# A change to a kernel

A Trainium2 kernel in raw Bass. Each change is traced through the code before it is run; then its result is given, and at the end why.

## The inputs

The reference program's inputs, by name, type and shape:

~~~text
x: float32 [1250, 1024]
src: int32 [20000]
dst: int32 [20000]
edge_type_8: int32 [20000]
L0_gnn_weight: float32 [8, 1024, 1024]
L0_gnn_root: float32 [1024, 1024]
L0_gnn_bias: float32 [1024]
L0_gnn_w_gate: float32 [2048, 1024]
L0_gnn_b_gate: float32 [1024]
L1_gnn_W: float32 [1024, 1024]
L1_gnn_b: float32 [1024]
~~~

## The kernel

This version passes the check below. Parts that the changes do not touch are left out, as marked.

~~~python
import concourse.bass as bass
from concourse import mybir
from contextlib import ExitStack
F32 = mybir.dt.float32
F32R = mybir.dt.float32r
F16 = mybir.dt.float16
BF16 = mybir.dt.bfloat16
I32 = mybir.dt.int32
I16 = mybir.dt.int16
ALU = mybir.AluOpType
ACT = mybir.ActivationFunctionType
AXIS_X = mybir.AxisListType.X
P = 128
N, D, R, E = 1250, 1024, 8, 20000
NT = (N + P - 1) // P
NPAD = NT * P
LAST = N - (NT - 1) * P
KT = D // P
HW = 512
EPART, ECOL = 125, E // 125
PAIR = 2 * P
NPAIR = (E + NT * (PAIR - 1)) // PAIR
ETILES = 2 * NPAIR
NKEY = NT * R
# ... lines 25 to 27 left out
UNITS_Y = 2 * R
TILES_BODY = 2 * NT
SUBSTEPS = 2 * TILES_BODY
YROWS = R * NPAD
NCOL = NPAD // 2
# ... lines 33 to 45 left out
def one_each(eng, at, step, last=None):
    body, s0 = at
    with eng.Fori(body, body + 2) as i:
        for n in range(SUBSTEPS):
            step(i, s0 + n, [((i - body) * SUBSTEPS + n, n)])
        if last is not None:
            last((i - body) * SUBSTEPS + (SUBSTEPS - 1), SUBSTEPS - 1)
# ... lines 53 to 55 left out
    if last is not None:
        last(NPAIR - 1, rest - 1)
def dense(eng, body, step, last=None):
    with eng.Fori(body, body + 2) as i:
        for s in range(SUBSTEPS):
            step(i, s, [((i - body) * DENSE + n, n) for n in DENSE_PAIRS[s]])
        if last is not None:
            last((i - body) * DENSE + (DENSE - 1), DENSE - 1)
# ... lines 64 to 70 left out
class Chain:
    def __init__(self, eng, sem):
        self.eng, self.sem, self.at, self.steps = eng, sem, 0, 0
    def link(self, ins):
        ins.then_inc(self.sem, 1)
        self.at = self.at + 1
        self.steps += 1
        self.eng.wait_ge(self.sem, self.at)
    def enter(self, turn, per_turn):
        self.before, self.steps = self.at, 0
        self.at = turn * per_turn + self.before
    def leave(self, turns, per_turn):
        assert self.steps == per_turn, (self.steps, per_turn)
        self.at = self.before + turns * per_turn
def gnn_resnorm_kernel(nc, x, src, dst, edge_type, w_rel, w_root, b_root, w_gate, b_gate, w_gcn, b_gcn, out):
    def dram(name, shape, dt=F32):
        return nc.dram_tensor(name, shape, dt, kind="Internal").ap()
    y_d = dram("y", ((UNITS_Y + 4) * NPAD, HW))
    agg_d = dram("agg", (NPAD, HW))
    x1_d = dram("x1", (NPAD, D))
    count_d = dram("edge_count", (P, NT * NPAD), I16)
    hhi_d = dram("h_hi", (KT * P, D))
    hlo_d = dram("h_lo", (KT * P, D))
    rec_d = dram("records", (P * ETILES, 4), I32)
    inv_d = dram("inverse_count", (P * NKEY, 1))
    ctx = ExitStack()
    with ctx:
# ... lines 98 to 100 left out
        for name, size in (("xt_hi", KT * NPAD * 4), ("xt_lo", KT * NPAD * 4), ("w_hi", 32 * KB), ("w_lo", 32 * KB),
                           ("work", 28 * KB), ("split_hi", 8 * KB), ("split_lo", 8 * KB), ("raw_w", 4 * KB),
# ... lines 103 to 105 left out
        def place(name, shape, dt, where, skip=0):
            return nc.alloc_sbuf_tensor_at(name, shape, dt, offset=at[where] + skip)
# ... lines 108 to 113 left out
            base += (size + 31) // 32 * 32
            return t
        XHI = place("XHI", [P, KT * NPAD], F32R, "xt_hi")
        XLO = place("XLO", [P, KT * NPAD], F32R, "xt_lo")
        WHI = place("WHI", [P, 2 * KT * HW], F32R, "w_hi")
        WLO = place("WLO", [P, 2 * KT * HW], F32R, "w_lo")
        WORK = place("WORK", [P, 7 * D], F32, "work")
        SPHI = place("SPHI", [P, 2 * D], F32R, "split_hi")
        SPLO = place("SPLO", [P, 2 * D], F32R, "split_lo")
        STAGE = place("STAGE", [P, 2, HW], F32, "stage")
        ONEHOT = place("ONEHOT", [P, 2, 2, P], F32R, "onehot")
        xhi = XHI[:, :].rearrange("p (k n) -> p k n", k=KT)
        xlo = XLO[:, :].rearrange("p (k n) -> p k n", k=KT)
        GCN = 2 * KT * HW
        gcn_hi = XHI[:, 0:GCN].rearrange("p (k n) -> p k n", k=KT)
# ... lines 129 to 135 stand in the diff
        gcn_raw = place("GCNRAW", [P, GCN], F32, "xt_lo")[:, :].rearrange("p (k n) -> p k n", k=KT)
        whi = WHI[:, :].rearrange("p (b k n) -> p b k n", b=2, k=KT)
        wlo = WLO[:, :].rearrange("p (b k n) -> p b k n", b=2, k=KT)
        hhi = WHI[:, :].rearrange("p (s n) -> p s n", s=KT)
        hlo = WLO[:, :].rearrange("p (s n) -> p s n", s=KT)
        sp_hi = SPHI[:, :].rearrange("p (r e n) -> p r e n", r=2, e=2)
        sp_lo = SPLO[:, :].rearrange("p (r e n) -> p r e n", r=2, e=2)
        HST_HI = place("HST_HI", [P, D], F32R, "stage")
        HST_LO = place("HST_LO", [P, D], F32R, "xt_hi", (UT + D) * 4)
        CIN = [place("CIN0", [P, NPAD], I16, "stage"), place("CIN1", [P, NPAD], I16, "raw_w")]
        U = WORK[:, 0:NT * HW].rearrange("p (g n) -> p g n", g=NT)
        COUNT = WORK[:, 0:NT * NPAD // 2].bitcast(I16).rearrange("p (g n) -> p g n", g=NT)
        RAW2 = place("RAW2", [P, 2, HW], F32, "raw_w")
        RAW3 = place("RAW3", [P, 2, HW], F32, "early")
# ... lines 150 to 156 stand in the diff
        GATE = place("GATE", [P, D], F32, "split_hi", 4 * D)[:, :]
        X1 = place("X1", [P, D], F32, "split_lo", 4 * D)[:, :]
        HLAST = place("HLAST", [P, 2, D], F32R, "work")
        res = [WORK[:, (2 + b) * D:(3 + b) * D] for b in range(2)]
        result = [WORK[:, (5 + b) * D:(6 + b) * D] for b in range(2)]
        CHUNK = 16
        KEYHOT = place("KEYHOT", [P, 2, CHUNK, NKEY], F16, "split_hi")
        LOCHOT = place("LOCHOT", [P, 2, CHUNK, P], F16, "split_lo")
        DSTHOT = place("DSTHOT", [P, 4, NCOL], BF16, "split_hi")
        SRCHOT = place("SRCHOT", [P, 4, P], BF16, "split_hi", 4 * NCOL * 2)
        TALLY = place("TALLY", [P, 2, NCOL], I32, "split_lo")
        WORTH = place("WORTH", [P, ETILES], F32, "raw_w")
        PADREC = place("PADREC", [P, ETILES, 4], I32, "split_hi")
        MEMB = WORK[0:EPART, 0:NT * ECOL].rearrange("p (g c) -> p g c", g=NT)
        SCAN = [WORK[0:EPART, (1 + b) * NT * ECOL:(2 + b) * NT * ECOL].rearrange("p (g c) -> p g c", g=NT) for b in range(2)]
        def temp(n, dt=F32):
            return WORK[0:EPART, NT * ECOL + n * ECOL:NT * ECOL + (n + 1) * ECOL].bitcast(dt)
        T_SRC, T_DST, T_TYPE, T_LOC, T_GRP, T_GRPF = temp(0, I32), temp(1, I32), temp(2, I32), temp(3, I32), temp(4, I32), temp(5)
# ... lines 175 to 177 left out
        EARLIER = WORK[0:EPART, 3 * NT * ECOL:3 * NT * ECOL + EPART]
        ONES = WORK[0:EPART, 3 * NT * ECOL + P:3 * NT * ECOL + 2 * P]
        KEY = place("KEY", [EPART, ECOL], F32, "onehot")
        REC = place("REC", [P, ETILES, 4], I32, "records")
        W_EDGE = place("W_EDGE", [P, ETILES], F32, "records", 16 * ETILES)
        RREC = place("RREC", [P, 2, RING, 4], I32, "records", 20 * ETILES)
        IOTA = small("IOTA", [P, P], F16)
        IDENT = small("IDENT", [P, P], F32)
# ... lines 186 to 188 left out
        DINV = small("DINV", [P, NT], F32)
        SRC_LOC = place("SRC_LOC", [P, ETILES], F32, "early")
        CELL = place("CELL", [P, ETILES], F32, "early", 4 * ETILES)
        ADDR = place("ADDR", [EPART, ECOL], I32, "early", 8 * ETILES)
        COLS = place("COLS", [P, NCOL], F16, "early", 8 * ETILES + 4 * ECOL)
        INV = place("INV", [P, NKEY], F32, "early", 8 * ETILES + 4 * ECOL + 2 * NCOL)
# ... lines 195 to 197 left out
        STATS = small("STATS", [P, 2, 6], F32)
# ... lines 199 to 204 left out
        PG = ctx.enter_context(nc.psum_tensor("PG", [P, 4, HW], F32))
        PM = ctx.enter_context(nc.psum_tensor("PM", [P, 4, HW], F32))
        def sem(name):
            return ctx.enter_context(nc.semaphore(name))
# ... lines 209 to 215 left out
        w_split = sem("w_split")
# ... lines 217 to 234 left out
        w_ready = sem("w_ready")
        deg_ready = sem("deg_ready")
        dinv_ready = sem("dinv_ready")
        hot_ready = sem("hot_ready")
        cells_done = sem("cells_done")
        cells_taken = sem("cells_taken")
        cells_added = sem("cells_added")
        count_out = sem("count_out")
        work_clear = sem("work_clear")
        got = [sem(f"got{b}") for b in range(ROWS)]
        msg_hi = sem("msg_hi")
        msg_split = sem("msg_split")
        pair_ready = sem("pair_ready")
        pair_done = sem("pair_done")
        pair_added = sem("pair_added")
# ... lines 250 to 255 stand in the diff
        gate_ready = sem("gate_ready")
        u_ready = sem("u_ready")
        u_turned = sem("u_turned")
        u_hi = sem("u_hi")
        u_split = sem("u_split")
        tanh_done = sem("tanh_done")
        z_done = sem("z_done")
        z_read = sem("z_read")
        x1_ready = sem("x1_ready")
        x1_turned = sem("x1_turned")
        x1_hi = sem("x1_hi")
        x1_split = sem("x1_split")
        x1_out = sem("x1_out")
        var_ready = sem("var_ready")
        rstd_ready = sem("rstd_ready")
        h_done = sem("h_done")
        h_hi = sem("h_hi")
        h_split = sem("h_split")
# ... lines 274 to 279 stand in the diff
        res_in = [sem(f"res_in{b}") for b in range(2)]
        bias1_in = sem("bias1_in")
        out_ready = sem("out_ready")
        out_done = [sem(f"out_done{b}") for b in range(2)]
        passed_pool = sem("passed_pool")
        passed_dve = sem("passed_dve")
        dve_chain = sem("dve_chain")
        pool_chain = sem("pool_chain")
        block = ctx.enter_context(nc.Block())
        def after(eng, s, value):
            if not (isinstance(value, int) and value <= 0):
                eng.wait_ge(s, value)
        @block.sync
        def _(sp):
            def load_w(raw, b, weight, h):
                for c in range(2):
                    rows = weight[c * (D // 2):(c + 1) * (D // 2), h * HW:(h + 1) * HW]
                    sp.dma_start(raw[:, c * (KT // 2):(c + 1) * (KT // 2), :],
                                 rows.rearrange("(k p) n -> p k n", p=P)).then_inc(w_in[b], 16)
            def load_unit(n, b, weight, h):
                sp.wait_ge(gemm_done, (n - 1) * NT)
                load_w(wraw[:, b, :, :], b, weight, h)
            def load_x(t):
                if t >= 2:
                    sp.wait_ge(x_turned, 2 * (t - 1))
                rows = min(P, N - t * P)
                sp.dma_start(XIN[0:rows, t % 2, :], x[t * P:t * P + rows, :]).then_inc(x_in[t % 2], 16)
            def first_unit(k):
                sp.dma_start(wraw[:, 0, k, :], w_rel[0][k * P:(k + 1) * P, 0:HW]).then_inc(w0_in[k], 16)
# ... lines 309 to 314 left out
            for temp_i, a in ((T_SRC, src), (T_DST, dst), (T_TYPE, edge_type)):
                sp.dma_start(temp_i, a.rearrange("(p c) -> p c", p=EPART)).then_inc(edges_in, 16)
# ... lines 317 to 321 left out
            for h in range(2):
                with sp.Fori(1 - h, R // 2) as i:
# ... lines 324 to 326 left out
            for n, (weight, h) in enumerate([(w_root, 0), (w_root, 1), (w_gate[D:2 * D], 0), (w_gate[D:2 * D], 1),
                                             (w_gate[0:D], 0)]):
                load_unit(UNITS_Y + n, n % 2, weight, h)
            root_d, gate_d = (y_d[u * NPAD:(u + 2) * NPAD, :].rearrange("(h n) c -> n h c", h=2) for u in (UNITS_Y, UNITS_Y + 2))
            def load_root(t):
                sp.dma_start(ROOT.rearrange("p (h n) -> p h n", h=2), root_d[bass.ds(t * P, P), :, :]).then_inc(u_in, 16)
            def load_u(t):
                after(sp, u_ready, t)
                sp.dma_start(SUMS, agg_d[bass.ds(t * P, P), :]).then_inc(u_in, 16)
                load_root(t)
            def load_z(t):
                after(sp, x1_ready, t)
                sp.dma_start(GATE.rearrange("p (h n) -> p h n", h=2), gate_d[bass.ds(t * P, P), :, :]).then_inc(z_in, 16)
                if isinstance(t, int) and t == NT - 1:
                    sp.dma_start(XROWS[0:LAST, :], x[t * P:N, :]).then_inc(z_in, 16)
                else:
                    sp.dma_start(XROWS, x[bass.ds(t * P, P), :]).then_inc(z_in, 16)
# ... lines 344 to 353 stand in the diff
            sp.dma_start(BIAS_GATE[:, :], b_gate.partition_broadcast(P)).then_inc(bias_gate_in, 16)
            for b in range(2):
                sp.wait_ge(y_out[b], 16 * (UNITS_Y + 4) * NT // 2)
            load_z(0)
            load_w(gcn_raw[:, :, 0:HW], 0, w_gcn, 0)
            sp.wait_ge(w_split, (UNITS_Y + 6) * KT)
            load_w(gcn_raw[:, :, HW:D], 1, w_gcn, 1)
            load_u(2)
            with sp.Fori(0, NT - 3) as i:
                load_z(i + 1)
                load_u(i + 3)
            load_z(NT - 2)
            load_z(NT - 1)
            sp.wait_ge(z_done, NT)
            for s in range(KT):
                sp.wait_ge(h_out, 32 * (s + 1))
                sp.dma_start(hhi[:, s, :].bitcast(F32), hhi_d[s * P:(s + 1) * P, :]).then_inc(h_in[s], 16)
                sp.dma_start(hlo[:, s, :].bitcast(F32), hlo_d[s * P:(s + 1) * P, :]).then_inc(h_in[s], 16)
            def load_c(d, b):
                after(sp, c_split, d - 1)
                sp.dma_start(CIN[b][:, :], count_d[:, bass.ds(d * NPAD, NPAD)]).then_inc(c_in[b], 16)
# ... lines 375 to 380 stand in the diff
            sp.wait_ge(h_done, NT)
            sp.dma_start(BIAS_GCN[:, :], b_gcn.partition_broadcast(P)).then_inc(bias1_in, 16)
            for b in range(2):
                load_res(b, b)
            with sp.Fori(1, NT // 2) as i:
                for b in range(2):
                    load_c(2 * i + b, b)
                    load_res(2 * i + b, b)
        @block.gpsimd
        def _(pool):
            chain = Chain(pool, pool_chain)
            link = chain.link
            link(nc.gpsimd.memset(IDENT[:, :], 0.0))
            nc.gpsimd.affine_select(out=IDENT[:, :], in_=IDENT[:, :], compare_op=ALU.not_equal, fill=1.0, base=0,
                                    pattern=[[-1, P]], channel_multiplier=1).then_inc(consts, 1)
# ... lines 396 to 399 left out
            link(nc.gpsimd.memset(EARLIER, 1.0))
# ... lines 401 to 406 left out
            link(nc.gpsimd.memset(WGOT[:, :, :], 0.0))
# ... lines 408 to 462 left out
            turns_w = ETILES // (2 * RING)
# ... lines 464 to 475 left out
            for run in range(2):
# ... lines 477 to 479 left out
                def gather_half(i, b, peeled, run=run):
                    if not (peeled and run == 0):
                        after(pool, msg_split, i * (2 * RING) + (run * ETILES + b * RING - RING))
# ... lines 483 to 485 left out
                    for j in range(RING):
                        tile = i * (2 * RING) + (run * ETILES + b * RING + j)
                        after(pool, msg_split, tile - (ROWS - 1))
                        pool.sem_inc(passed_pool, 1)
                        pool.indirect_dma_start(
                            out=raw[j % ROWS], out_offset=None, in_=y_d[0:(run + 1) * YROWS, :],
                            in_offset=bass.IndirectOffsetOnAxis(ap=IDX[:, b, j:j + 1], axis=0),
                            bounds_check=(run + 1) * YROWS - 1, oob_is_err=False).then_inc(got[j % ROWS], 16)
                if run == 0:
                    pool.wait_ge(w_ready, 2 * turns_w)
                for b in range(2):
                    if run == 0 and b == 0:
                        gather_half(0, b, True)
                    else:
                        gather_half(0, b, False)
                with pool.Fori(1, turns_w) as i:
                    for b in range(2):
                        gather_half(i, b, False)
                if run == 0:
                    pool.wait_ge(pair_added, NPAIR + AHEAD)
# ... lines 506 to 513 stand in the diff
            def rstd(t):
                pool.wait_ge(var_ready, t + 1)
                nc.gpsimd.tensor_tensor(RSTD[:, :], VAR[:, :], MINUS_HALF[:, 0:1], ALU.pow).then_inc(rstd_ready, 1)
            add_root(0)
            add_root(1)
            pool.wait_ge(bias_gate_in, 16)
            add_gate(0)
            rstd(0)
            add_root(2)
            with pool.Fori(0, NT - 3) as i:
                add_gate(i + 1)
                rstd(i + 1)
                add_root(i + 3)
            for t in (NT - 2, NT - 1):
                add_gate(t)
                rstd(t)
# ... lines 530 to 534 left out
        def _(pe):
            def turn_x(t):
# ... lines 537 to 539 left out
                for half in range(2):
                    g = 2 * t + half
                    after(pe, x_split, g - 3)
                    for j in range(4):
                        k = 4 * half + j
                        last = pe.transpose(PM[:, g % 4, j * P:(j + 1) * P], XIN[:, t % 2, k * P:(k + 1) * P], IDENT[:, :])
                    last.then_inc(x_turned, 1)
            def gemm(i, jt, b, first_unit=False):
# ... lines 548 to 550 left out
                if b == 0:
                    if t == 0 and not first_unit:
                        pe.wait_ge(w_split, i * (2 * KT) + KT * (j + 1))
# ... lines 554 to 556 left out
                for k in range(4 * b, 4 * b + 4):
                    if first_unit and t == 0:
                        pe.wait_ge(w_split, k + 1)
                    for n, (lhs, rhs) in enumerate(((xhi, whi), (xhi, wlo), (xlo, whi))):
                        last = pe.matmul(PG[:, bank, :], lhs[:, k, t * P:(t + 1) * P], rhs[:, j % 2, k, :],
                                         start=(k == 0 and n == 0), stop=(k == KT - 1 and n == 2))
                if b == 1:
                    last.then_inc(gemm_done, 1)
            def count_pair(pair, n):
                pe.wait_ge(hot_ready, pair + 1)
                pe.wait_ge(cells_taken, pair + (AHEAD - 1))
                for e in range(2):
                    for h in range(2):
                        last = pe.matmul(PM[:, 2 * (n % 2) + h, 0:NCOL // 2], SRCHOT[:, (2 * n + e) % 4, :],
                                         DSTHOT[:, (2 * n + e) % 4, h * (NCOL // 2):(h + 1) * (NCOL // 2)],
                                         start=(e == 0), stop=(e == 1))
                last.then_inc(cells_done, 1)
            def message_pair(pair, n, run):
                pair = pair + run * NPAIR
                pe.wait_ge(pair_ready, pair * 2 + 2)
                pe.wait_ge(msg_split, pair * 2 + 2)
                pe.wait_ge(pair_added, pair - 1 + AHEAD)
                for e in range(2):
                    for a, part in enumerate((sp_hi, sp_lo)):
                        last = pe.matmul(PM[:, n % 2, :], ONEHOT[:, n % 2, e, :], part[:, n % 2, e, :],
                                         start=(e == 0 and a == 0), stop=(e == 1 and a == 1))
                last.then_inc(pair_done, 1)
# ... lines 584 to 593 left out
            for jt in range(TILES_BODY):
# ... lines 595 to 600 left out
                if jt == 14:
# ... lines 602 to 604 left out
                    pe.matmul(PM[:, 1, 0:NT], WORK[0:EPART, 3 * NT * ECOL + P:3 * NT * ECOL + 2 * P], T10[0:EPART, 0, :],
                              start=True, stop=True).then_inc(offsets, 1)
            for jt in range(TILES_BODY):
                gemm(1, jt, 0)
                gemm(1, jt, 1)
                if 1 <= jt <= ECOL // CHUNK:
                    c = jt - 1
                    pe.wait_ge(chunk_ready, c + 1)
                    for e in range(CHUNK):
                        last = pe.matmul(PM[:, 3, 0:NKEY], LOCHOT[0:EPART, c % 2, e, :], KEYHOT[0:EPART, c % 2, e, :],
                                         start=(c == 0 and e == 0), stop=(c == ECOL // CHUNK - 1 and e == CHUNK - 1))
                    last.then_inc(chunk_done, 1)
            plain((2, 0), COUNT_AT, steps(None))
            one_each(pe, COUNT_AT, steps(count_pair))
            plain(phase_end(COUNT_AT), RUN0_AT, steps(None))
            one_each(pe, RUN0_AT, steps(lambda pair, n: message_pair(pair, n, 0)))
            plain(phase_end(RUN0_AT), (RUN1_BODY, 0), steps(None))
            dense(pe, RUN1_BODY, steps(lambda pair, n: message_pair(pair, n, 1)))
            def turn_u(t):
                pe.wait_ge(u_ready, t + 1)
                after(pe, u_split, t)
                for k in range(KT):
                    last = pe.transpose(PM[:, k // 4, (k % 4) * P:(k % 4 + 1) * P], USUM[:, k * P:(k + 1) * P], IDENT[:, :])
                last.then_inc(u_turned, 1)
            def gate(t):
# ... lines 630 to 638 stand in the diff
                last.then_inc(z_done, 1)
            def turn_x1(t):
                pe.wait_ge(x1_ready, t + 1)
                after(pe, x1_split, t)
                for k in range(KT):
                    last = pe.transpose(PM[:, 2 + k // 4, (k % 4) * P:(k % 4 + 1) * P], X1[:, k * P:(k + 1) * P], IDENT[:, :])
                last.then_inc(x1_turned, 1)
            def conv_in(t):
# ... lines 647 to 655 stand in the diff
                last.then_inc(h_done, 1)
            pe.wait_ge(w_split, (UNITS_Y + 5) * KT)
            turn_u(0)
            gate(0)
            turn_u(1)
            gate(1)
            turn_x1(0)
            turn_u(2)
            conv_in(0)
            turn_x1(1)
            with pe.Fori(1, NT - 2) as i:
                gate(i + 1)
                turn_u(i + 2)
                conv_in(i)
                turn_x1(i + 1)
            gate(NT - 1)
            conv_in(NT - 2)
# ... lines 673 to 698 stand in the diff
            with pe.Fori(1, NT // 2) as i:
                for b in range(2):
                    conv(2 * i + b, b, False)
        @block.scalar
        def _(act):
            def x_high(t):
                for half in range(2):
                    g = 2 * t + half
                    act.wait_ge(x_turned, g + 1)
                    nc.scalar.activation(xhi[:, 4 * half:4 * half + 4, t * P:(t + 1) * P],
                                         PM[:, g % 4, :].rearrange("p (k n) -> p k n", k=4), ACT.Copy).then_inc(x_hi, 1)
            def w_high(k, high, raw):
                nc.scalar.activation(high[:, k, :], raw[:, k, :], ACT.Copy).then_inc(w_hi, 1)
            def evac(i, jt):
                q = i * TILES_BODY + jt
# ... lines 714 to 716 left out
                nc.scalar.activation(STAGE[:, b, :], PG[:, jt % 4, :], ACT.Copy).then_inc(evac_done, 1)
# ... lines 718 to 729 left out
            def msg_high(pair, n, run):
                for e in range(2):
                    act.wait_ge(got[(2 * n + e) % ROWS], pair * 4 + (run * NPAIR * 4 + 16 - 4 * (n % 4)))
                    if e == 0:
                        act.wait_ge(pair_done, pair + (run * NPAIR - 1 + AHEAD))
                    act.wait_ge(w_ready, 2 * (ETILES // (2 * RING)))
                    nc.scalar.activation(sp_hi[:, n % 2, e, :], raw[(2 * n + e) % ROWS], ACT.Copy,
# ... lines 737 to 778 left out
            def gate_high():
                act.wait_ge(w_in[1], (UNITS_Y + 6) // 2 * 32)
                for k in range(KT):
                    w_high(k, whi[:, 1, :, :], wraw[:, 1, :, :])
            def gcn_high(h):
                cols = slice(h * HW, (h + 1) * HW)
                act.wait_ge(w_in[h], (UNITS_Y + 7 + h) // 2 * 32)
                for k in range(KT):
                    w_high(k, gcn_hi[:, :, cols], gcn_raw[:, :, cols])
            def u_high(t):
                act.wait_ge(u_turned, t + 1)
                after(act, z_done, t)
                for half in range(2):
                    nc.scalar.activation(ut_hi[:, half * HW:(half + 1) * HW], PM[:, half, :], ACT.Copy).then_inc(u_hi, 1)
            def tanh_u(t):
                act.wait_ge(u_ready, t + 1)
                after(act, x1_ready, t)
                nc.scalar.activation(TANH, USUM, ACT.Tanh).then_inc(tanh_done, 1)
            def h_high(t, d0, d1):
                act.wait_ge(h_done, t + 1)
                act.wait_ge(dinv_ready, 1)
                for half, d_ap in ((0, d0), (1, d1)):
                    nc.scalar.activation(d_ap, PG[:, 2 + half, :], ACT.Copy, scale=DINV[:, bass.ds(t, 1)]).then_inc(h_hi, 1)
# ... lines 802 to 819 left out
            for b in range(2):
                act.wait_ge(y_out[b], 16 * (UNITS_Y + 4) * NT // 2)
            def tile_body(t, staged):
                if t_in(t + 2):
                    u_high(t + 2)
                if staged:
                    after(act, h_out, t * 32)
                    h_high(t, HST_HI[:, 0:HW], HST_HI[:, HW:D])
                else:
                    place_h = HLAST[:, 0, :] if t == NT - 2 else ut_hi
                    h_high(t, place_h[:, 0:HW], place_h[:, HW:D])
# ... lines 831 to 836 left out
            def t_in(t):
                return not isinstance(t, int) or t < NT
# ... lines 839 to 859 left out
        def _(dve):
            chain = Chain(dve, dve_chain)
            link = chain.link
            V = nc.vector
            def x_low(t):
                for half in range(2):
# ... lines 866 to 869 left out
                    V.tensor_tensor(dst_ap, PM[:, g % 4, :].rearrange("p (k n) -> p k n", k=4), hi_ap,
                                    ALU.subtract).then_inc(x_split, 1)
            def w_low(m, k, high, low, raw):
                dve.wait_ge(w_hi, m + 1)
                V.tensor_tensor(low[:, k, :], raw[:, k, :], high[:, k, :].bitcast(F32), ALU.subtract).then_inc(w_split, 1)
# ... lines 875 to 879 left out
            def edge_fields():
                dve.wait_ge(edges_in, 48)
                V.tensor_scalar(T_GRP, T_DST, 7, None, ALU.logical_shift_right)
                link(V.tensor_scalar(T_LOC, T_DST, P - 1, None, ALU.bitwise_and))
                V.tensor_copy(T_GRPF, T_GRP)
                V.tensor_copy(T_LOCF, T_LOC)
                link(V.tensor_copy(REC[0:EPART, 0:ECOL, 2].bitcast(F32), T_LOC))
                link(V.scalar_tensor_tensor(KEY[:, :], T_GRPF, float(R), T_TYPE, ALU.mult, ALU.add))
                V.scalar_tensor_tensor(REC[0:EPART, 0:ECOL, 1], T_LOCF, float(NKEY), KEY[:, :], ALU.mult, ALU.add)
                V.scalar_tensor_tensor(REC[0:EPART, 0:ECOL, 0], T_TYPE, float(NPAD), T_SRC, ALU.mult, ALU.add)
                link(V.tensor_copy(REC[0:EPART, 0:ECOL, 3], T_SRC))
            def membership():
                for g in range(NT):
                    last = V.tensor_scalar(MEMB[:, g, :], T_GRPF, float(g), None, ALU.is_equal)
                link(last)
            def scan_step(n):
# ... lines 896 to 898 left out
                link(V.tensor_tensor(b[:, :, s:ECOL], a[:, :, s:ECOL], a[:, :, 0:ECOL - s], ALU.add))
            SCANS = (ECOL - 1).bit_length()
            PREFIX = SCAN[(SCANS - 1) % 2]
            def group_starts():
                dve.wait_ge(offsets, 1)
                link(V.tensor_scalar(T10I[:, :], PM[:, 1, 0:NT], float(PAIR - 1), None, ALU.add))
                link(V.tensor_scalar(T10I[:, :], T10I[:, :], 8, 8, ALU.logical_shift_right, ALU.logical_shift_left))
                link(V.tensor_copy(T10[:, 1, :], T10I[:, :]))
                link(V.memset(T10[:, 2, 0:1], 0.0))
                for g in range(1, NT):
                    link(V.tensor_tensor(T10[:, 2, g:g + 1], T10[:, 2, g - 1:g], T10[:, 1, g - 1:g], ALU.add))
                link(V.scalar_tensor_tensor(T10[0:EPART, 3, :], PM[0:EPART, 0, 0:NT], -1.0, T10[0:EPART, 2, :], ALU.add, ALU.add))
            def positions_a():
                link(V.tensor_tensor(PREFIX, PREFIX, T10[0:EPART, 3, :].unsqueeze(2).to_broadcast([EPART, NT, ECOL]), ALU.add))
                link(V.tensor_tensor(PREFIX, PREFIX, MEMB, ALU.mult))
            def positions_b():
                link(V.tensor_reduce(O_POS, PREFIX.rearrange("p g c -> p c g"), AXIS_X, ALU.add))
                link(V.tensor_copy(O_POSI, O_POS))
                V.tensor_scalar(O_LANE, O_POSI, P - 1, None, ALU.bitwise_and)
                link(V.tensor_scalar(O_TILE, O_POSI, 7, None, ALU.logical_shift_right))
                V.scalar_tensor_tensor(ADDR[:, :], O_LANE, float(ETILES), O_TILE, ALU.mult, ALU.add).then_inc(pos_ready, 1)
            def pair_groups():
                dve.wait_ge(consts, 7)
                link(V.memset(PAIRSUM[:, 0, :], 0.0))
                for g in range(1, NT):
                    link(V.scalar_tensor_tensor(PAIRSUM[:, 0, :], PAIRSUM[:, 1, :], T10[0:1, 2, g:g + 1], PAIRSUM[:, 0, :],
                                                ALU.is_ge, ALU.add))
                link(V.tensor_copy(GROUP[:, :], PAIRSUM[:, 0, :]))
            def sort_step(n):
                if n == 0:
                    edge_fields()
                elif n == 1:
                    membership()
                elif n - 2 < SCANS:
                    scan_step(n - 2)
                elif n == SCANS + 2:
                    V.tensor_copy(T10[0:EPART, 0, :], PREFIX[:, :, ECOL - 1]).then_inc(rows_total, 1)
                elif n == 15:
                    group_starts()
                elif n == 16:
                    positions_a()
                elif n == 17:
                    positions_b()
                elif n == 18:
# ... lines 943 to 953 left out
            def inverse_counts():
                dve.wait_ge(chunk_done, ECOL // CHUNK)
                link(V.tensor_scalar(INV[:, :], PM[:, 3, 0:NKEY], 1.0, None, ALU.max))
                V.reciprocal(INV[:, :], INV[:, :]).then_inc(inv_ready, 1)
                link(V.tensor_reduce(DEG[:, :], PM[:, 3, 0:NKEY].rearrange("p (g r) -> p g r", g=NT), AXIS_X, ALU.add))
                V.tensor_scalar(DEG[:, :], DEG[:, :], 1.0, None, ALU.add).then_inc(deg_ready, 1)
            def count_setup():
                dve.wait_ge(sorted_in, 16)
                t_loc = WORK[:, 0:ETILES].bitcast(I32)
                t_grp = WORK[:, ETILES:2 * ETILES].bitcast(I32)
                V.tensor_scalar(t_loc, REC[:, :, 3], P - 1, None, ALU.bitwise_and)
                link(V.tensor_scalar(t_grp, REC[:, :, 3], 7, None, ALU.logical_shift_right))
                V.tensor_copy(SRC_LOC[:, :], t_loc)
                t_dst = WORK[:, 2 * ETILES:3 * ETILES].bitcast(I32)
                t_half = WORK[:, 3 * ETILES:4 * ETILES].bitcast(I32)
                t_odd = WORK[:, 4 * ETILES:5 * ETILES].bitcast(I32)
                link(V.tensor_copy(t_dst, REC[:, :, 2].bitcast(F32)))
                V.tensor_scalar(t_half, t_dst, 1, None, ALU.arith_shift_right)
                link(V.tensor_scalar(t_odd, t_dst, 1, None, ALU.bitwise_and))
                V.tensor_scalar(WORTH[:, :], t_odd, float(HIGH_CELL - 1), 1.0, ALU.mult, ALU.add)
                link(V.scalar_tensor_tensor(CELL[:, :], t_grp, float(P // 2), t_half, ALU.mult, ALU.add))
                link(V.memset(WORK[:, 0:NT * NPAD // 2].bitcast(I32), 0))
                for g in range(NT):
                    last = V.tensor_copy(COUNT[:, g, g * P:(g + 1) * P], IDENT[:, :])
                link(last)
            def count_hot(pair, n):
                dve.wait_ge(cells_done, pair + (AHEAD - 1))
                for e in range(2):
# ... lines 982 to 984 left out
                    last = V.tensor_scalar(DSTHOT[:, s, :], COLS[:, :], CELL[:, tile], WORTH[:, tile], ALU.is_equal, ALU.mult)
                last.then_inc(hot_ready, 1)
            def group_of(pair):
                return dve.value_load(GROUP[0:1, bass.ds(pair, 1)], min_val=0, max_val=NT - 1)
            def count_add(pair, n):
# ... lines 990 to 992 left out
                V.tensor_tensor(acc, acc, TALLY[:, n % 2, :].bitcast(I16), ALU.add).then_inc(cells_added, 1)
                dve.wait_ge(cells_added, pair + 1 + AHEAD)
            def msg_low(pair, n, run):
# ... lines 996 to 998 left out
                for e in range(2):
                    dve.wait_ge(msg_hi, pair * 2 + (2 * run * NPAIR + e + 1))
                    V.scalar_tensor_tensor(sp_lo[:, n % 2, e, :], raw[(2 * n + e) % ROWS], W_EDGE[:, bass.ds(pair * 2 + e, 1)],
                                           sp_hi[:, n % 2, e, :].bitcast(F32), ALU.mult, ALU.subtract).then_inc(msg_split, 1)
            def msg_add(pair, n, run):
# ... lines 1004 to 1006 left out
                V.tensor_tensor(acc, acc, PM[:, n % 2, :], ALU.add).then_inc(pair_added, 1)
                dve.wait_ge(pair_added, pair + (run * NPAIR + 1 + AHEAD))
            def steps(prepare, add):
                def step(i, s, pairs):
                    i, s = normal(i, s)
                    for pair, n in pairs:
                        prepare(pair, n)
                        if n > 0:
                            add(pair - 1, n - 1)
# ... lines 1016 to 1045 left out
            V.memset(WORK[:, 0:NT * HW], 0.0).then_inc(work_clear, 1)
            dve.wait_ge(work_clear, 1)
            plain(phase_end(COUNT_AT), RUN0_AT, nothing)
            def add0(pair, n):
                msg_add(pair, n, 0)
            def add1(pair, n):
                msg_add(pair, n, 1)
            one_each(dve, RUN0_AT, steps(lambda pair, n: msg_low(pair, n, 0), add0), add0)
            dve.wait_ge(agg_out, 16)
            V.tensor_scalar(REC[:, :, 0], REC[:, :, 0], float(YROWS), None, ALU.add)
            V.memset(WORK[:, 0:NT * HW], 0.0).then_inc(work_clear, 1)
            dve.wait_ge(work_clear, 2)
            plain(phase_end(RUN0_AT), (RUN1_BODY, 0), nothing)
            dense(dve, RUN1_BODY, steps(lambda pair, n: msg_low(pair, n, 1), add1), add1)
            def gate_low():
                for k in range(KT):
                    w_low((UNITS_Y + 5) * KT + k, k, whi[:, 1, :, :], wlo[:, 1, :, :], wraw[:, 1, :, :])
            def gcn_low(h):
                cols = slice(h * HW, (h + 1) * HW)
# ... lines 1065 to 1071 stand in the diff
            def make_u(t):
                dve.wait_ge(root_ready, t + 1)
                after(dve, u_turned, t)
                after(dve, tanh_done, t)
                V.tensor_tensor(USUM[:, 0:HW], SUMS, ROOT[:, 0:HW], ALU.add)
                V.tensor_tensor(USUM[:, HW:D], U[:, bass.ds(t, 1), :].rearrange("p a n -> p (a n)"), ROOT[:, HW:D],
                                ALU.add).then_inc(u_ready, 1)
            def u_low(t):
                dve.wait_ge(u_hi, t * 2 + 2)
                V.tensor_tensor(ut_lo[:, 0:HW], PM[:, 0, :], ut_hi[:, 0:HW].bitcast(F32), ALU.subtract)
                V.tensor_tensor(ut_lo[:, HW:D], PM[:, 1, :], ut_hi[:, HW:D].bitcast(F32), ALU.subtract).then_inc(u_split, 1)
            def norm(y, ready, t):
                for h in range(2):
                    last = V.bn_stats(STATS[:, h, :], y[:, h * HW:(h + 1) * HW])
                link(last)
                dve.sem_inc(passed_dve, 1)
                link(V.bn_aggr(MV[:, :], STATS[:, :, :].rearrange("p a b -> p (a b)")))
                V.tensor_scalar(VAR[:, :], MV[:, 1:2], EPS, None, ALU.add).then_inc(var_ready, 1)
                dve.wait_ge(rstd_ready, t + 1)
                V.tensor_scalar(y, y, MV[:, 0:1], RSTD[:, 0:1], ALU.subtract, ALU.mult).then_inc(ready, 1)
            def make_x1(t):
                dve.wait_ge(tanh_done, t + 1)
                dve.wait_ge(gate_ready, t + 1)
                V.tensor_tensor(TANH, TANH, XROWS, ALU.subtract)
                dve.wait_ge(z_done, t + 1)
                V.tensor_tensor(GATE[:, 0:HW], PG[:, 0, :], GATE[:, 0:HW], ALU.add)
                V.tensor_tensor(GATE[:, HW:D], PG[:, 1, :], GATE[:, HW:D], ALU.add).then_inc(z_read, 1)
# ... lines 1099 to 1101 left out
                link(V.tensor_tensor(GATE, GATE, TANH, ALU.mult))
                link(V.scalar_tensor_tensor(X1, XROWS, 2.0, GATE, ALU.mult, ALU.add))
                norm(X1, x1_ready, t)
            def h_low(t, high, low):
                dve.wait_ge(h_hi, t * 2 + 2)
                sc = DINV[:, bass.ds(t, 1)]
                V.scalar_tensor_tensor(low[:, 0:HW], PG[:, 2, :], sc, high[:, 0:HW].bitcast(F32), ALU.mult, ALU.subtract)
                V.scalar_tensor_tensor(low[:, HW:D], PG[:, 3, :], sc, high[:, HW:D].bitcast(F32), ALU.mult,
                                       ALU.subtract).then_inc(h_split, 1)
            def x1_low(t):
                dve.wait_ge(x1_hi, t * 2 + 2)
                V.tensor_tensor(SPLO[:, 0:HW], PM[:, 2, :], SPHI[:, 0:HW].bitcast(F32), ALU.subtract)
                V.tensor_tensor(SPLO[:, HW:D], PM[:, 3, :], SPHI[:, HW:D].bitcast(F32), ALU.subtract).then_inc(x1_split, 1)
# ... lines 1115 to 1122 left out
            gcn_low(0)
            x1_low(0)
            gcn_low(1)
            with dve.Fori(0, NT - 3) as i:
                chain.enter(i, X1_STEPS)
                u_low(i + 2)
                make_x1(i + 1)
                h_low(i, HST_HI[:, :], HST_LO[:, :])
                x1_low(i + 1)
                make_u(i + 3)
            chain.leave(NT - 3, X1_STEPS)
            u_low(NT - 1)
            make_x1(NT - 2)
            h_low(NT - 3, HST_HI[:, :], HST_LO[:, :])
            x1_low(NT - 2)
# ... lines 1138 to 1151 stand in the diff
                after(dve, out_done[b], (d - b) * 8)
                for h in range(2):
                    last = V.scalar_tensor_tensor(y[:, h * HW:(h + 1) * HW], PG[:, 2 * b + h, :], DINV[:, bass.ds(d, 1)],
                                                  BIAS_GCN[:, h * HW:(h + 1) * HW], ALU.mult, ALU.add)
                last.then_inc(conv_read, 1)
                dve.wait_ge(conv_read, d + 1)
# ... lines 1158 to 1164 stand in the diff
            def two_tiles(i):
                counts_split(2 * i + 2, 0)
                finish(2 * i + 1, 1)
                counts_split(2 * i + 3, 1)
# ... lines 1169 to 1177 stand in the diff
_OUTS = [((N, D), 'float32')]
def kernel(**inputs):
    import numpy as _np
    import concourse.bacc as _bacc
    from concourse import mybir as _mybir
    from concourse.bass_utils import run_bass_kernel_spmd as _run
    nc = _bacc.Bacc("TRN2", target_bir_lowering=False, num_devices=1)
    arrays, args = {}, []
    for name in _INS:
        a = _np.ascontiguousarray(inputs[name])
        arrays[f"in_{name}_dram"] = a
        args.append(nc.dram_tensor(f"in_{name}_dram", a.shape, _mybir.dt.from_np(a.dtype), kind="ExternalInput").ap())
    for i, (shape, dtype) in enumerate(_OUTS):
        dt = _mybir.dt.from_np(_np.dtype(dtype))
        args.append(nc.dram_tensor(f"out_{i}_dram", shape, dt, kind="ExternalOutput").ap())
# ... lines 1193 to 1195 left out
~~~

## The check

Each version is built for the chip and then run in the instruction-level simulator with its race detector on. The run must end, and the outputs must be finite and agree with the reference within bounds. A version can fail by a data race, a semaphore race, a deadlock, NaN or inf, wrong values, a read of memory that it has not written, or a refusal by the build. The simulator fills memory that was never written with NaN and refuses most reads of bytes that still belong to an earlier tile. The race detector takes semaphore waits and drains, with what follows from them, as order. Queue order serves between TensorE's matmuls and transposes, except in the row-tile case below; on another engine it does not order a compute instruction's write after an earlier compute instruction's read, whatever the distance. It also counts as data races, when nothing orders them, two engines on one PSUM bank and 32-partition quadrant, reads included; two matmuls from different row tiles of one tiling mode into one bank and quadrant; and two Pool instructions in which different Q7 cores both read or both write the same 16 partitions, the cores being counted from each operand's start partition. A wait on an engine's compute instruction covers its earlier compute instructions. Most reads of SBUF or PSUM bytes last written under another tensor's name are refused, padding included.

## Change 1, to the kernel above

~~~diff
--- before.py
+++ after.py
@@ -129,7 +129,6 @@
         gcn_lo = XLO[:, 0:GCN].rearrange("p (k n) -> p k n", k=KT)
         UT = GCN
         ut_hi, ut_lo = XHI[:, UT:UT + D], XLO[:, UT:UT + D]
-        BIAS_ROOT = place("BIAS_ROOT", [P, D], F32, "raw_w")
         BIAS_GATE = place("BIAS_GATE", [P, D], F32, "xt_lo", (UT + D) * 4)
         BIAS_GCN = place("BIAS_GCN", [P, D], F32, "xt_hi", 4 * NPAD * 4)
         wraw = place("WRAW", [P, 2 * KT * HW], F32, "w_lo")[:, :].rearrange("p (b k n) -> p b k n", b=2, k=KT)
@@ -150,7 +149,8 @@
         raw = [WORK[:, 5 * D + r * HW:5 * D + (r + 1) * HW] for r in range(4)] + [RAW2[:, 0, :], RAW2[:, 1, :], RAW3[:, 0, :], RAW3[:, 1, :]]
         ROWS = len(raw)
         XIN = WORK[:, 5 * D:7 * D].rearrange("p (r n) -> p r n", r=2)
-        USUM, ROOT = WORK[:, 5 * D:6 * D], WORK[:, 6 * D:7 * D]
+        BIAS_ROOT, ROOT = WORK[:, 5 * D:6 * D], WORK[:, 6 * D:7 * D]
+        USUM = place("USUM", [P, D], F32, "raw_w")[:, :]
         SUMS = place("SUMS", [P, HW], F32, "onehot")[:, :]
         XROWS = place("XROWS", [P, D], F32, "records")[:, :]
         TANH = place("TANH", [P, D], F32, "early")[:, :]
@@ -250,6 +250,7 @@
         agg_out = sem("agg_out")
         bias_in = sem("bias_in")
         bias_gate_in = sem("bias_gate_in")
+        sums0_in = sem("sums0_in")
         u_in = sem("u_in")
         z_in = sem("z_in")
         root_ready = sem("root_ready")
@@ -274,6 +275,7 @@
         h_out = sem("h_out")
         h_in = [sem(f"h_in{s}") for s in range(KT)]
         c_in = [sem(f"c_in{b}") for b in range(2)]
+        c_high = sem("c_high")
         c_split = sem("c_split")
         conv_done = sem("conv_done")
         conv_read = sem("conv_read")
@@ -344,10 +346,12 @@
             for b in range(2):
                 sp.wait_ge(y_out[b], 16 * (UNITS_Y + 2) * NT // 2)
             sp.wait_ge(agg_out, 16)
-            sp.wait_ge(msg_split, 2 * ETILES)
+            sp.wait_ge(msg_split, 2 * ETILES - (ROWS - 2))
+            sp.dma_start(BIAS_ROOT, b_root.partition_broadcast(P)).then_inc(bias_in, 16)
+            sp.wait_ge(msg_split, 2 * ETILES - (ROWS - 4))
             load_root(0)
-            sp.dma_start(BIAS_ROOT[:, :], b_root.partition_broadcast(P)).then_inc(bias_in, 16)
-            sp.dma_start(USUM[:, 0:HW], agg_d[0:P, :]).then_inc(u_in, 16)
+            sp.wait_ge(msg_split, 2 * ETILES - (ROWS - 6))
+            sp.dma_start(USUM[:, 0:HW], agg_d[0:P, :]).then_inc(sums0_in, 16)
             load_unit(UNITS_Y + 5, 1, w_gate[0:D], 1)
             load_u(1)
             sp.wait_ge(gemm_done, (UNITS_Y + 4) * NT)
@@ -375,6 +379,7 @@
             def load_res(d, b):
                 after(sp, out_ready, d - 1)
                 sp.dma_start(res[b], x1_d[bass.ds(d * P, P), :]).then_inc(res_in[b], 16)
+            sp.wait_ge(tanh_done, NT)
             for b in range(2):
                 load_c(b, b)
             sp.wait_ge(x1_out, 16 * NT)
@@ -506,8 +511,8 @@
                     pool.dma_start(agg_d[0:NPAD, :].rearrange("(g p) n -> p g n", p=P), U).then_inc(agg_out, 16)
             pool.wait_ge(bias_in, 16)
             def add_root(t):
-                pool.wait_ge(u_in, t * 32 + 32)
-                nc.gpsimd.tensor_tensor(ROOT, ROOT, BIAS_ROOT[:, :], ALU.add).then_inc(root_ready, 1)
+                pool.wait_ge(u_in, t * 32 + 16)
+                nc.gpsimd.tensor_tensor(ROOT, ROOT, BIAS_ROOT, ALU.add).then_inc(root_ready, 1)
             def add_gate(t):
                 pool.wait_ge(z_in, t * 32 + 32)
                 nc.gpsimd.tensor_tensor(GATE, GATE, BIAS_GATE[:, :], ALU.add).then_inc(gate_ready, 1)
@@ -630,9 +635,9 @@
                 pe.wait_ge(u_split, t + 1)
                 after(pe, z_read, t)
                 for h in range(2):
-                    if h == 1 and isinstance(t, int) and t == 0:
-                        pe.wait_ge(w_split, (UNITS_Y + 6) * KT)
                     for k in range(KT):
+                        if h == 1 and isinstance(t, int) and t == 0:
+                            pe.wait_ge(w_split, (UNITS_Y + 5) * KT + k + 1)
                         for n, (lhs, rhs) in enumerate(((ut_hi, whi), (ut_hi, wlo), (ut_lo, whi))):
                             last = pe.matmul(PG[:, h, :], lhs[:, k * P:(k + 1) * P], rhs[:, h, k, :],
                                              start=(k == 0 and n == 0), stop=(k == KT - 1 and n == 2))
@@ -647,9 +652,9 @@
                 pe.wait_ge(x1_split, t + 1)
                 after(pe, h_split, t)
                 for h in range(2):
-                    if isinstance(t, int) and t == 0:
-                        pe.wait_ge(w_split, (UNITS_Y + 7 + h) * KT)
                     for k in range(KT):
+                        if isinstance(t, int) and t == 0:
+                            pe.wait_ge(w_split, (UNITS_Y + 6 + h) * KT + k + 1)
                         for n, (lhs, rhs) in enumerate(((SPHI, gcn_hi), (SPHI, gcn_lo), (SPLO, gcn_hi))):
                             last = pe.matmul(PG[:, 2 + h, :], lhs[:, k * P:(k + 1) * P], rhs[:, k, h * HW:(h + 1) * HW],
                                              start=(k == 0 and n == 0), stop=(k == KT - 1 and n == 2))
@@ -673,26 +678,27 @@
             turn_x1(NT - 1)
             conv_in(NT - 1)
             def conv(d, b, first):
-                pe.wait_ge(c_split, d + 1)
+                pe.wait_ge(c_high, d + 1)
                 after(pe, conv_read, d - 1)
-                order = [KT, KT + 1] + list(range(KT))
-                for at_s, s in enumerate(order):
+                order = [KT] + list(range(KT)) + [KT + 1]
+                def h_parts(s):
+                    if s < KT:
+                        return hhi[:, s, :], hlo[:, s, :]
+                    return (HLAST[:, 0, :], HLAST[:, 1, :]) if s == KT else (ut_hi, ut_lo)
+                for s in order:
                     if first and s < KT:
                         pe.wait_ge(h_in[s], 32)
                     if first and s >= KT:
                         pe.wait_ge(h_split, s + 1)
-                    c_hi = XHI[:, b * NPAD + s * P:b * NPAD + (s + 1) * P]
-                    c_lo = XLO[:, b * NPAD + s * P:b * NPAD + (s + 1) * P]
-                    if s < KT:
-                        r_hi, r_lo = hhi[:, s, :], hlo[:, s, :]
-                    elif s == KT:
-                        r_hi, r_lo = HLAST[:, 0, :], HLAST[:, 1, :]
-                    else:
-                        r_hi, r_lo = ut_hi, ut_lo
-                    for n, (lhs, rhs) in enumerate(((c_hi, r_hi), (c_hi, r_lo), (c_lo, r_hi))):
+                    for n, part in enumerate(h_parts(s)):
                         for h in range(2):
-                            last = pe.matmul(PG[:, 2 * b + h, :], lhs, rhs[:, h * HW:(h + 1) * HW],
-                                             start=(at_s == 0 and n == 0), stop=(at_s == NT - 1 and n == 2))
+                            pe.matmul(PG[:, 2 * b + h, :], XHI[:, b * NPAD + s * P:b * NPAD + (s + 1) * P], part[:, h * HW:(h + 1) * HW],
+                                      start=(s == order[0] and n == 0), stop=False)
+                pe.wait_ge(c_split, d + 1)
+                for s in order:
+                    for h in range(2):
+                        last = pe.matmul(PG[:, 2 * b + h, :], XLO[:, b * NPAD + s * P:b * NPAD + (s + 1) * P],
+                                         h_parts(s)[0][:, h * HW:(h + 1) * HW], start=False, stop=(s == order[-1]))
                 last.then_inc(conv_done, 1)
             for b in range(2):
                 conv(b, b, b == 0)
@@ -1065,7 +1071,7 @@
                 for k in range(KT):
                     w_low((UNITS_Y + 6 + h) * KT + k, k, gcn_hi[:, :, cols], gcn_lo[:, :, cols], gcn_raw[:, :, cols])
             def make_first_u():
-                dve.wait_ge(u_in, 32)
+                dve.wait_ge(sums0_in, 16)
                 dve.wait_ge(root_ready, 1)
                 V.tensor_tensor(USUM[:, 0:HW], USUM[:, 0:HW], ROOT[:, 0:HW], ALU.add)
                 V.tensor_tensor(USUM[:, HW:D], U[:, 0, :], ROOT[:, HW:D], ALU.add).then_inc(u_ready, 1)
@@ -1138,14 +1144,18 @@
             make_x1(NT - 1)
             h_low(NT - 2, HLAST[:, 0, :], HLAST[:, 1, :])
             x1_low(NT - 1)
-            h_low(NT - 1, ut_hi, ut_lo)
-            def counts_split(d, b):
+            def counts_high(d, b):
                 dve.wait_ge(c_in[b], (d - b) * 8 + 16)
                 dve.wait_ge(h_done, NT)
                 after(dve, conv_done, d - 1)
-                hi = XHI[:, b * NPAD:(b + 1) * NPAD]
-                link(V.tensor_copy(hi, CIN[b][:, :]))
-                V.tensor_tensor(XLO[:, b * NPAD:(b + 1) * NPAD], CIN[b][:, :], hi.bitcast(F32), ALU.subtract).then_inc(c_split, 1)
+                V.tensor_copy(XHI[:, b * NPAD:(b + 1) * NPAD], CIN[b][:, :]).then_inc(c_high, 1)
+            def counts_low(d, b):
+                dve.wait_ge(c_high, d + 1)
+                V.tensor_tensor(XLO[:, b * NPAD:(b + 1) * NPAD], CIN[b][:, :], XHI[:, b * NPAD:(b + 1) * NPAD].bitcast(F32),
+                                ALU.subtract).then_inc(c_split, 1)
+            def counts_split(d, b):
+                counts_high(d, b)
+                counts_low(d, b)
             def finish(d, b):
                 y = result[b]
                 dve.wait_ge(conv_done, d + 1)
@@ -1158,7 +1168,9 @@
                 dve.wait_ge(res_in[b], (d - b) * 8 + 16)
                 link(V.scalar_tensor_tensor(y, y, 0.0, res[b], ALU.max, ALU.add))
                 norm(y, out_ready, d + NT)
-            counts_split(0, 0)
+            counts_high(0, 0)
+            h_low(NT - 1, ut_hi, ut_lo)
+            counts_low(0, 0)
             counts_split(1, 1)
             dve.wait_ge(bias1_in, 16)
             finish(0, 0)
@@ -1169,9 +1181,9 @@
                 finish(2 * i + 2, 0)
             two_tiles(0)
             with dve.Fori(1, NT // 2 - 1) as i:
-                chain.enter(i - 1, 8)
+                chain.enter(i - 1, 6)
                 two_tiles(i)
-            chain.leave(NT // 2 - 2, 8)
+            chain.leave(NT // 2 - 2, 6)
             finish(NT - 1, 1)
 _INS = ['x', 'src', 'dst', 'edge_type_8', 'L0_gnn_weight', 'L0_gnn_root', 'L0_gnn_bias', 'L0_gnn_w_gate', 'L0_gnn_b_gate',
         'L1_gnn_W', 'L1_gnn_b']
~~~

### Trace

1. Hunks in order.
 - `BIAS_ROOT` leaves `raw_w` for `WORK[:, 5D:6D]`; `USUM` leaves that place for `raw_w`.
 - New semaphores `sums0_in`, `c_high`.
 - SP: three staged `msg_split` waits; DMAs to `BIAS_ROOT`, `ROOT`, `USUM`; `sums0_in` replaces a `u_in` increment.
 - SP: `tanh_done >= NT` before `load_c`.
 - Pool: `add_root` waits `t * 32 + 16`.
 - PE: `gate(0)` and `conv_in(0)` wait per k on `w_split`.
 - PE: `conv` is reordered into a high pass and a low pass, with `c_high` and `c_split`.
 - DVE: `make_first_u` waits `sums0_in`; `counts_split` is split in two; the last `h_low` moves; chain count goes from 8 to 6.

2. Can the new DMAs hit `raw` buffers still in use? E = 20000 and NT = 10 give NPAIR = 22550 // 256 = 88, ETILES = 176, 352 tiles over two runs. 352 and 176 are multiples of ROWS = 8, so tiles 344..351 use `raw[0..7]`.
 - `2 * ETILES - (ROWS - 2)` = 346: tiles 344 and 345 are split, which frees raw[0] and raw[1], floats 5D..6D, exactly `BIAS_ROOT`.
 - 348 frees raw[2] and raw[3], which is `ROOT`.
 - 350 frees raw[4] and raw[5], the `RAW2` bytes of `USUM`.
 `msg_low` waits `msg_hi` before it increments `msg_split`, and Scalar waited on `got`. So the gather's write and both reads are behind each wait. U ends at 10 * 512 = 5D, so `msg_add` does not meet `BIAS_ROOT`.

3. Does the DVE write of `USUM[:, HW:D]` follow its own read of raw[5]? Queue order would not suffice on that engine. The final `msg_add` waits `pair_added`, an increment later than the last `msg_low`, and that covers the read. The other half comes by DMA under the name `USUM`, and `make_first_u` waits `sums0_in` 16. Both halves therefore carry the right name before the transposes and Tanh read them.

4. `u_in` counts: `load_root(0)` gives 16; each `load_u(t)` adds 32, so after t it is 16 + 32t. `add_root(0)` waits 16, `add_root(1)` 48, `add_root(9)` 304. Could `load_u(1)` help fill the first 16? It waits `u_ready` 1, which follows `root_ready` 1, which follows the first wait. For t >= 1 each wait is the full total, so two DMAs sharing the semaphore do not matter. `make_u(t)` gets `SUMS` through `root_ready`.

5. `BIAS_ROOT` must live until `add_root(9)`. `result[0]` takes the same WORK bytes, first written in `finish(0, 0)`. DVE waited `root_ready` 10 in `make_u(9)`, so the Pool read is behind it. `HLAST` covers 0..2D and `res` 2D..4D, both clear of it.

6. `USUM` now shares `raw_w` with `CIN1`, and `load_c(1, 1)` has no wait of its own because d - 1 = 0. Readers of the last `USUM` are Tanh and the PE transposes. The new `sp.wait_ge(tanh_done, NT)` closes the first. The earlier `sp.wait_ge(z_done, NT)` closes the second, since `gate(9)` follows `turn_u(9)` on PE. Sizes fit: 4096 bytes for `USUM`, 2560 for `CIN1`.
 Does the new wait stop SP for ever? `tanh_u(9)` needs `u_ready` 10 and `x1_ready` 9, neither of which needs a later SP load.

7. `gate(0)`, h = 1: `gate_low` gives `w_low` index 21 * 8 + k, so `w_split` reaches 168 + k + 1 after slice k. PE waits just that; k = 7 gives 176, the old value. `conv_in(0)`: index (22 + h) * 8 + k against a wait of (22 + h) * 8 + k + 1; h = 1, k = 7 gives 192. `x1_low(0)` sits between `gcn_low(0)` and `gcn_low(1)` on DVE and waits `x1_hi` 2 from Scalar, whose PE input, `turn_x1(0)`, is issued before `conv_in(0)`. Later t inherit the full waits.

8. `counts_high(0, 0)` now precedes `h_low(9)`. Is there a cycle? It waits `c_in[0]` 16, so SP must reach `load_c(0, 0)`: that needs `h_out` 256, i.e. tiles 0..7, whose `h_low` calls end with `h_low(NT - 3)` earlier on DVE. `h_done` 10 needs `conv_in(9)`: `x1_split` 10 and `h_split` 9, both earlier on DVE. `h_high(9)` on Scalar needs `h_done` and free `ut_hi`, not the counts. No cycle.

9. Trace `conv(0, 0, True)`: `c_high` 1, then s = 8 waits `h_split` 9, s = 0..7 wait `h_in[s]` 32, s = 9 waits `h_split` 10, then `c_split` 1. DVE runs `counts_high(0)`, `h_low(9)`, `counts_low(0)`, so all are met.
 PSUM: conv(0) writes banks 0 and 1 while `h_low(9)` reads 2 and 3. The last reads of banks 0 and 1 in `make_x1(9)` precede `x1_split` 10, which PE waited. conv(1) writes banks 2 and 3 only after `c_high` 2, which DVE issues after `h_low(9)`; that call waited `h_hi` 20, covering Scalar's reads.

10. Accumulation: `start` is true only at s = 8, n = 0, once per bank. The Trainium skill's PSUM page makes such a first matmul clear the bits of the whole bank, and the groups sit in separate banks. Terms are hi*hi, hi*lo and lo*hi over all ten s; `stop` is at s = 9 of the low pass. HLAST is tile 8 and `ut_hi` tile 9, matching the count columns. The values are the old sum in another order.

11. `counts_high` writes `XHI[0:1280]` or `[1280:2560]`, old `gcn_hi` bytes, after `h_done` 10; `ut_hi` starts at 8192 and `BIAS_GCN` at 5120. For d >= 2, `conv_done` d - 1 means conv(d - 2) has finished both passes on that slot. `counts_low` waits `c_high` d + 1 before reading the copy, which replaces the lost `link`. `load_c(d)` waits `c_split` d - 1, after both reads of that CIN slot.

12. Chain: `finish` links once and `norm` twice, so two tiles make 6. The removed link also fenced DVE's reuse of `MV` after the previous `norm`; the `c_high` wait and `dve.wait_ge(conv_read, d + 1)` still do. Trips i = 1, 2, 3 use bases 0, 6, 12; `leave` adds 18.

13. Weighing: no fault was found. The riskiest access is the `CIN1` load over `USUM`, closed by `tanh_done` NT together with `z_done` NT; next is the early DMA into raw[0..4], closed by the 346, 348, 350 thresholds. Left-out Scalar lines carry the `h_out` stores, but no printed line makes them depend on the moved calls. The forecast is that the check passes.

Verdict before the run: it passes the check (chance of passing: 88 in 100).

### Result

The version passed the check.

## Why change 1 passed

A near version failed with a data race:

~~~text
RaceCondition: Single-core race (core 0)
WRITE(CIN1_65) without proper synchronization with prior op READ(USUM_68) which is Activation instruction #1139, but this WRITE is only synchronized with Activation instructions through #1135. The current op is SDMA packets on HWDGE queue of SP (qSPDynamicHW) engines 0,1,2,3,4,5,6,7,8,9,10,11,12,13,14,15 (#126 on engine 0).
Prior Instruction I-11664 : ACT Activation wait:S[x1_ready]>=R[Activation_tmp_11633] out=[dt.float32@TANH_71_set:[[1024, 128], [1, 1024]]] in=[dt.float32@USUM_68_set:[[1024, 128], [1, 1024]], 0, 1, 0] func=ActivationFunctionType.Tanh  update:S[tanh_done]++1
[cut]
~~~

From that version to this one:

~~~diff
--- before.py
+++ after.py
@@ -380,4 +380,5 @@
                 after(sp, out_ready, d - 1)
                 sp.dma_start(res[b], x1_d[bass.ds(d * P, P), :]).then_inc(res_in[b], 16)
+            sp.wait_ge(tanh_done, NT)
             for b in range(2):
                 load_c(b, b)
~~~

The weakest place is `raw_w`. The change moves `USUM` there, where `CIN1` also lives; in the version before, `USUM` was `WORK[:, 5 * D:6 * D]`, so the two never met. `load_c(1, 1)` calls `after(sp, c_split, d - 1)` with 0, which emits no wait.

SP's earlier waits do not cover the last reader. `z_done` NT covers the PE transposes, since `gate(9)` follows `turn_u(9)`. `h_out` reaches 256 with the stores of tiles 0 to 7, and no wait ahead of those stores covers the last Tanh. Neither covers the last `nc.scalar.activation(TANH, USUM, ACT.Tanh)`.

The near version lacks only `sp.wait_ge(tanh_done, NT)`. Its message names the pair: WRITE of `CIN1_65` by SP's DMA against READ of `USUM_68` by the Tanh, Activation #1139, with order known only through #1135. The added wait asks for ten increments of `tanh_done`, one per Tanh, so the tenth read is finished before either count load is issued.

The rule comes from the check's terms and the message: a DMA write needs a semaphore path from the earlier read on another engine. The Trainium skill's overview agrees that engines run in parallel and synchronize only through semaphores. The wait closes no cycle, because `tanh_u(9)` needs `u_ready` 10 and `x1_ready` 9, and neither depends on a later SP load.

On a chip. No chip run of this version is shown, and a pass in the simulator leaves that open.

The trace in hindsight. Step 6 decided it: it found the `raw_w` overlap, saw that `load_c(1, 1)` carries no wait, and gave the Tanh reader to `tanh_done` and the transposes to `z_done`. The near version's message confirms that the first of these is needed. Recounted: 352 tiles over both runs, thresholds 346, 348 and 350, a last `u_in` wait of 304, `w_split` 176 and 192, and a chain of 6 per trip. The pass settles the moved `h_low` and the shortened chain as far as the checker sees. Step 13 rested in part on left-out Scalar lines for the `h_out` stores.

To carry over. When a buffer is moved onto bytes that a later DMA load fills, list every engine that still reads it and find the wait on the loading queue that covers each one's last read; a wait on one reader does not speak for another unless that reader's engine had itself waited for the other, directly or through other waits.
